# A change to a kernel

A Trainium2 kernel in raw Bass. Each change is traced through the code before it is run; then its result is given, and at the end why.

## The inputs

From the reference program:

~~~python
kernel_name = 'mk_seq_preln_d1_jaxref_r4_9ed6d1'
_drawn_inputs = setup_inputs
def setup_inputs(seed: int=0):
    np.random.seed(seed)
    _w = jnp.asarray
    def _L0_attn_setup():
        import jax, jax.numpy as jnp
        import numpy as np
        DIM = 256
        HEADS = 16
        DIM_HEAD = 64
        DIM_INNER = HEADS * DIM_HEAD
        def rms_norm(x, gamma):
            eps = 1e-12
            norm = jnp.maximum(jnp.linalg.norm(x, axis=-1, keepdims=True), eps)
            return x / norm * x.shape[-1] ** 0.5 * (gamma + 1.0)
        key = jax.random.key(seed)
        k1, k2, k3 = jax.random.split(key, 3)
        x = jax.random.normal(k1, (2, 512, DIM), dtype=jnp.float32)
        gamma = jnp.zeros((DIM,), dtype=jnp.float32)
        w_qkv = jax.random.normal(k2, (DIM, DIM_INNER * 3), dtype=jnp.float32) * DIM ** (-0.5)
        w_out = jax.random.normal(k3, (DIM_INNER, DIM), dtype=jnp.float32) * DIM_INNER ** (-0.5)
        return {'x': x, 'gamma': gamma, 'w_qkv': w_qkv, 'w_out': w_out}
    _L0_attn_in = _L0_attn_setup()
    def _L0_ffn_setup():
        import jax, jax.numpy as jnp
        import numpy as np
        NUM_EXPERTS = 8
        TOP_K = 2
        key = jax.random.key(seed)
        ks = jax.random.split(key, 4)
        B, S, H, F = (4, 1024, 256, 1024)
        x = jax.random.normal(ks[0], (B, S, H), dtype=jnp.float32)
        router_w = jax.random.normal(ks[1], (H, NUM_EXPERTS), dtype=jnp.float32) * 0.02
        w1 = jax.random.normal(ks[2], (H, F), dtype=jnp.float32) * 0.02
        b1 = jnp.zeros((F,), dtype=jnp.float32)
        w2 = jax.random.normal(ks[3], (F, H), dtype=jnp.float32) * 0.02
        b2 = jnp.zeros((H,), dtype=jnp.float32)
        return {'x': x, 'router_w': router_w, 'w1': w1, 'b1': b1, 'w2': w2, 'b2': b2}
    _L0_ffn_in = _L0_ffn_setup()
    _d = {'L0_attn_x': _L0_attn_in['x'], 'L0_attn_gamma': _L0_attn_in['gamma'], 'L0_attn_w_qkv': _L0_attn_in['w_qkv'], 'L0_attn_w_out': _L0_attn_in['w_out'], 'L0_ffn_router_w': _L0_ffn_in['router_w'], 'L0_ffn_w1': _L0_ffn_in['w1'], 'L0_ffn_b1': _L0_ffn_in['b1'], 'L0_ffn_w2': _L0_ffn_in['w2'], 'L0_ffn_b2': _L0_ffn_in['b2']}
    _x0 = _d['L0_attn_x']
    _d['L0_attn_x'] = jax.random.normal(jax.random.fold_in(jax.random.key(seed), 1), (8, 512, 256), dtype=_x0.dtype)
    del _x0
    return _d
def setup_inputs(seed=0):
    import zlib
    import numpy as np
    out = dict(_drawn_inputs(seed))
    spreads = {'L0_attn_gamma': (0.0, 0.416), 'L0_ffn_b1': (0.0, 0.1), 'L0_ffn_b2': (0.0, 0.1)}
    factors = {'L0_ffn_router_w': 8.0}
    for name, (base, spread) in spreads.items():
        noise = np.random.default_rng([zlib.crc32(name.encode()), seed]).standard_normal(out[name].shape)
        drawn = base * np.exp(spread * noise) if base else spread * noise
        out[name] = jnp.asarray(drawn.astype(out[name].dtype))
    for name, factor in factors.items():
        out[name] = (out[name] * factor).astype(out[name].dtype)
    return out
~~~

## The kernel

This version passes the check below. Parts that the changes do not touch are left out, as marked.

~~~python
from contextlib import ExitStack
import concourse.bass as bass
from concourse import mybir
F32 = mybir.dt.float32
F32R = mybir.dt.float32r
ALU = mybir.AluOpType
ACT = mybir.ActivationFunctionType
AX = mybir.AxisListType
P = 128
B, SEQ, D = 8, 512, 256
HEADS, DH = 16, 64
INNER = HEADS * DH
FF = 1024
EXPERTS = 8
TT = SEQ // P
KT = D // P
FT = FF // P
PAIRS = HEADS // 2
NPAIR = B * PAIRS
NHEAD = B * HEADS
NUNIT = 2 * NHEAD
# ... lines 22 to 32 left out
UP_SLOT = NUNIT
# ... lines 34 to 45 left out
def plan_aux():
    plan, index, place_of = {}, {}, []
    for step in range(FIRST_STEP, LAST_STEP + 1):
# ... lines 49 to 58 left out
        place = 2 if step < 11 else 1
# ... lines 60 to 75 left out
    for tile in range(TT):
        task = ("out", 2 * B - 1, tile)
        index[task] = len(index)
        last_out.append((index[task], 0, *task))
    return plan, index, place_of, last_out
def layer_kernel(nc, x, gamma_cols, w_qkv, w_out, router_w, w1, b1_cols, w2, b2_rows, ident, out):
    aux_at, aux_index, aux_place, last_out = plan_aux()
    x_v = x.rearrange("b (p t) d -> b p t d", t=TT)
    out_v = out.rearrange("b (p t) d -> b p t d", t=TT)
    x1_dram = nc.dram_tensor("x1_scratch", (B, P, TT, D), F32, kind="Internal").ap()
# ... lines 86 to 90 left out
    with ExitStack() as ctx:
        def sb(name, shape, dt, scope=ctx):
            return scope.enter_context(nc.sbuf_tensor(name, shape, dt))
        def sem(name):
            return ctx.enter_context(nc.semaphore(name))
        ps = ctx.enter_context(nc.psum_tensor("ps", [P, 8, 512], F32))
        wbig = [sb("wbig_hi", [P, KT * 3 * INNER], F32R), sb("wbig_lo", [P, KT * 3 * INNER], F32R)]
        wqkv = [w[:, :].rearrange("p (k n) -> p k n", k=KT) for w in wbig]
        w1s = [w[:, 0:KT * FF].rearrange("p (k n) -> p k n", k=KT) for w in wbig]
        w2s = [w[:, KT * FF:KT * FF + FT * D].rearrange("p (k n) -> p k n", k=FT) for w in wbig]
        identity = sb("identity", [P, P], F32)
        gain = sb("gain", [P, KT], F32)
        gamma_sb = sb("gamma_sb", [P, KT], F32)
        b1_sb = sb("b1_sb", [P, FT], F32)
        rw_sb = sb("rw_sb", [P, KT, EXPERTS], F32)
        rw_parts = sb("rw_parts", [P, KT, 2 * EXPERTS], F32R)
# ... lines 107 to 115 left out
        xin = sb("xin", [P, TT, D], F32)
        xres = sb("xres", [P, TT, D], F32)
        xn = sb("xn", [P, TT, D], F32)
        xT = [sb("xT_hi", [P, KT, SEQ], F32R), sb("xT_lo", [P, KT, SEQ], F32R)]
        QL, QH, KH, KL = range(4)
        nat = sb("nat", [P, 2, 4, SEQ], F32R)
        NPROB = 3
        prob = sb("prob", [P, NPROB, 1024], F32)
# ... lines 124 to 127 left out
        halves_out = sb("halves_out", [P, 2, 2, SEQ], F32, att)
        att_hi_v = sb("att_hi_v", [P, SEQ], F32, att)
        att_lo_v = sb("att_lo_v", [P, SEQ], F32, att)
        NATT = 7
        attT = [sb("attT_hi", [P, NATT, SEQ], F32R, att), sb("attT_lo", [P, NATT, SEQ], F32R, att)]
        negmax = sb("negmax", [P, 4, 2], F32, att)
# ... lines 134 to 143 stand in the diff
        f_y = sb("f_y", [P, 2, 2, D], F32, ffn)
        f_o = sb("f_o", [P, 2, TT, D], F32, ffn)
        r_logitT = sb("r_logitT", [2 * EXPERTS, SEQ], F32, ffn)
        r_half = sb("r_half", [P, TT, EXPERTS], F32, ffn)
        r_logit = sb("r_logit", [P, TT, EXPERTS], F32, ffn)
# ... lines 149 to 189 left out
        s_pt = sem("probabilities_transposed")
        s_pthi = sem("pT_hi_done")
        s_ptlo = sem("pT_lo_done")
# ... lines 193 to 198 left out
        s_auxfull = sem("aux_block_in_psum")
        s_auxhi = sem("aux_hi_done")
        s_aux = sem("aux_block_done")
        s_x1 = sem("x1_stored")
        s_fx1 = [sem(f"f_x1_loaded{i}") for i in range(3)]
# ... lines 204 to 215 left out
        s_hlo = sem("hidden_lo")
# ... lines 217 to 220 left out
        block = ctx.enter_context(nc.Block())
        def aux_bank(block_no):
            last = block_no - last_out[0][0]
            if last >= 0:
                return PS_LAST_OUT[last]
            return PS_AUX[aux_place[block_no]]
        N_CONST = 2
        N_CHUNKS = 12
        def weight_chunk(i):
# ... lines 230 to 234 left out
                c = slice((i - 6) * 4, (i - 6) * 4 + 4)
                return wout_v[:, c, :], [w[:, c, :].rearrange("p k n -> p (k n)") for w in wout]
            if i < 10:
                return w1_v[:, i - 8, :], [w[:, i - 8, :] for w in w1s]
            c = slice((i - 10) * 4, (i - 10) * 4 + 4)
# ... lines 240 to 248 stand in the diff
        def first_columns(g, w):
            return w[:, :, 0:2, g * P:(g + 1) * P] if g < 2 else w[:, :, 2, 0:2 * P]
        first_source = [first_columns(g, w_qkv.rearrange("(k p) (c n) -> p k c n", p=P, c=3)) for g in range(3)]
        first_parts = [[first_columns(g, w[:, :].rearrange("p (k c n) -> p k c n", k=KT, c=3)) for w in wbig]
                       for g in range(3)]
        def weight_stage(i):
            stage = stage_of[i]
            if stage < NPROB:
                whole = prob[:, stage, :]
# ... lines 258 to 264 left out
        def wait_weight_split(eng, i):
            if i in POOL_CHUNKS:
                eng.wait_ge(s_wlo_pool, POOL_CHUNKS.index(i) + 1)
            else:
                eng.wait_ge(s_wlo, i + 1 - sum(j < i for j in POOL_CHUNKS))
        def load_weight(sp, i):
            if nth_in_stage[i]:
                wait_weight_split(sp, max(j for j in range(i) if stage_of[j] == stage_of[i]))
            sp.dma_start(weight_stage(i), weight_chunk(i)[0]).then_inc(s_wload[stage_of[i]], 16)
        def weight_slots(slot):
            return slot_of_chunks.get(slot, [])
        def ln_task(slot):
            b, step = divmod(slot - LN_SLOT, SPB)
            return (b + 1, step) if step < 9 and 0 <= b + 1 <= B else None
# ... lines 279 to 284 stand in the diff
        def even_tile(n):
            t, u = divmod(n, 2)
            return [p[:, t % 2, :, u * P:(u + 1) * P].rearrange("p a (r q) -> p a r q", r=2) for p in pT]
        def v_slots(quad, t):
            return vbuf[:, quad % 2, t].rearrange("p (g h) (x d) -> p g (h x) d", g=2, x=2)
        def bank_blocks(bank):
            return ps[:, bank, :].rearrange("p (a q) -> p a q", a=2 * TT)
        def two_bank_blocks(bank):
            return ps[:, bank:bank + 2, :].rearrange("p r (a q) -> p a r q", a=2 * TT)
        @block.sync
        def _(sp):
            for t in range(TT):
                sp.dma_start(xin[:, t, :], x_v[0][:, t, :]).then_inc(s_x_first[t], 16)
            for k in range(KT):
                sp.dma_start(first_stage[0][:, k], first_source[0][:, k]).then_inc(s_first_load[0], 16)
            sp.dma_start(identity[:, :], ident).then_inc(s_const, 16)
            sp.dma_start(gamma_sb[:, :], gamma_cols).then_inc(s_const, 16)
            for k in range(KT):
                sp.dma_start(first_stage[1][:, k], first_source[1][:, k]).then_inc(s_first_load[1], 16)
            for k in range(KT):
                sp.dma_start(first_stage[2][:, k], first_source[2][:, k]).then_inc(s_first_load[2], 16)
            for i in range(7):
                load_weight(sp, i)
            sp.dma_start(b1_sb[:, :], b1_cols).then_inc(s_router, 16)
            for k in range(KT):
                sp.dma_start(rw_sb[:, k, :], rw_v[:, k, :]).then_inc(s_router, 16)
            def regroup(pair):
                src = halves_out[:, pair % 2]
                sp.wait_ge(s_halves, 2 * pair + 2)
                if pair >= 1:
                    sp.wait_ge(s_att, pair)
                sp.dma_start(att_hi_v[0:DH, :], src[0:DH, 0, :]).then_inc(s_merge, 16)
# ... lines 317 to 324 stand in the diff
                    else:
                        sp.wait_ge(s_xn, b + 1)
                    sp.dma_start(xin[:, :, :], x_v[b + 2]).then_inc(s_x, 16)
                if rel == 24 and b + 2 == B:
                    sp.wait_ge(s_xn, B - 1)
                    sp.wait_ge(s_x1, 16)
                    sp.dma_start(f_x1[0], x1_dram[0]).then_inc(s_fx1[0], 16)
                pair = (slot - 7) // 4
                if rel % 4 == 3 and 0 <= pair < NPAIR:
                    regroup(pair)
                if rel == 19 and 1 <= b < B:
                    sp.wait_ge(s_aux, aux_index[("out", 2 * b - 1, TT - 1)] + 1)
                    sp.dma_start(x1_dram[b - 1], xres[:, :, :]).then_inc(s_x1, 16)
                if rel == 20 and 0 <= b < B:
                    if b >= 1:
                        sp.wait_ge(s_x1, 16 * b)
                    sp.dma_start(xres[:, :, :], x_v[b]).then_inc(s_xres, 16)
# ... lines 342 to 355 stand in the diff
            sp.dma_start(x1_dram[B - 1], xres[:, :, :]).then_inc(s_x1, 16)
            sp.wait_ge(s_x1, 16 * B)
            load_x1(2)
            for c in range(B):
                store_out(c, 0)
                store_out(c, 1)
                if c + 3 < B:
                    load_x1(c + 3)
            for i in range(2):
                sp.wait_ge(s_out[i], 32 * (B // 2))
        @block.tensor
        def _(pe):
# ... lines 368 to 373 left out
            def scores(n):
                pair, tile = divmod(n, TT)
                if tile == 0:
                    pe.wait_ge(s_aux, aux_index[("k", pair)] + 1)
                if n == 0:
                    pe.wait_ge(s_q_first, 1)
                if n == 1:
                    pe.wait_ge(s_aux, aux_index[("q", 0)] + 1)
# ... lines 382 to 384 left out
                part = nat[:, pair % 2]
                for q_part, k_part in ((QH, KH), (QL, KH)):
                    for h in range(2):
                        rows = slice(h * DH, (h + 1) * DH)
                        pe.matmul(ps[:, PS_SCORE[n % 2] + h, :], part[rows, q_part, q0:q0 + P], part[rows, k_part, :],
                                  start=q_part == QH, stop=False)
                for h in range(2):
                    rows = slice(h * DH, (h + 1) * DH)
                    pe.matmul(ps[:, PS_SCORE[n % 2] + h, :], part[rows, QH, q0:q0 + P], part[rows, KL, :],
                              start=False, stop=True).then_inc(s_score, 1)
            def transpose_prob(n):
# ... lines 396 to 398 left out
                before_first, before_rest = aux_of(step - 1)
                before_rest = [block for block in before_rest if block[1] < 4]
                if n == 1:
                    pe.wait_ge(s_aux, aux_index[("v", 0, 1)] + 1)
                if n % 2:
                    if before_first:
                        pe.wait_ge(s_aux, before_first[-1][0] + 1)
                    elif n >= 2:
                        pe.wait_ge(s_ptlo, 2 * (n - 2) + 2)
                    if step >= 3:
                        pe.wait_ge(s_halves, step - 2)
                else:
                    if before_rest:
                        pe.wait_ge(s_aux, before_rest[-1][0] + 1)
                    if n >= 2:
                        pe.wait_ge(s_ptlo, 2 * (n - 2) + 2)
                for a in range(2 * TT):
                    for r in range(2):
                        rows = slice(r * DH, (r + 1) * DH)
                        ins = pe.transpose(ps[:, bank + r, a * DH:(a + 1) * DH],
                                           prob[rows, n % NPROB, a * P:(a + 1) * P], identity[rows, rows])
                        if a == 2 * TT - 1:
                            ins.then_inc(s_pt, 1)
# ... lines 422 to 431 stand in the diff
                                            pT[part][:, t % 2, h * TT + k, :], start=part == 0 and k == 0,
                                            stop=part == 1 and k == TT - 1)
                ins.then_inc(s_pv, 1)
            def aux(step, block_no, place, kind, *args):
                tile = 2 * step - 3 if place == 1 else 2 * step - 2
                same_bank = [j + 1 for j in range(block_no) if aux_bank(j) == aux_bank(block_no)]
                if place and 0 <= tile < NUNIT:
                    pe.wait_ge(s_ptlo, 2 * tile + (1 if place == 1 else 2))
                elif same_bank:
                    pe.wait_ge(s_aux, same_bank[-1])
                if kind in "qkv" and block_no >= 4:
                    pe.wait_ge(s_aux, max(j for (name, *_), j in aux_index.items() if name == "xt" and j < block_no) + 1)
                bank = ps[:, aux_bank(block_no), :]
                if kind == "xt":
                    b, k = args
# ... lines 447 to 457 left out
                elif kind in "qk":
                    pair, = args
                    base = (kind == "k") * INNER + pair % PAIRS * P
# ... lines 461 to 464 left out
                    elif pair == 2:
                        wait_weight_split(pe, 1 if kind == "q" else 3)
                    for k in range(KT):
                        if pair == 0:
                            pe.wait_ge(s_aux, aux_index[("xt", 0, k)] + 1)
                        ins = products(bank, [w[:, k, base:base + P] for w in wqkv],
                                       [v[:, k, :] for v in xT], k == 0, k == KT - 1)
                elif kind == "v":
                    quad, part = args
# ... lines 474 to 493 left out
                ins.then_inc(s_auxfull, 1)
            def wait_x2_split(c):
                if c == 0:
                    pe.wait_ge(s_aux, aux_index[("xt", B, KT - 1)] + 1)
# ... lines 498 to 524 left out
            def up(c, f):
                n = c * FT + f
                if n == 0:
                    wait_x2_split(0)
                    wait_weight_split(pe, 9)
                    pe.wait_ge(s_exp, 2 * NUNIT - 2)
# ... lines 531 to 536 left out
            def down(c, tile):
                part, t = divmod(tile, 2)
                if c >= 1 and t == 0:
                    pe.wait_ge(s_fy, 2 * (c - 1) + part + 1)
# ... lines 541 to 548 left out
            def keep_warm(count):
                for n in range(count):
                    pe.matmul(ps[:, PS_SCORE[1], :], pT[0][:, 0, 0, 0:P], pT[0][:, 0, 0:2, :], start=True, stop=True)
            pe.wait_ge(s_warm, 1)
            for step in range(FIRST_STEP, LAST_STEP + 1):
                keep_warm(WARM.get(step, 0))
                first, rest = aux_of(step)
                tail = 2 * step - UP_SLOT
                if 0 <= 2 * step - 3 < NUNIT:
                    transpose_prob(2 * step - 3)
                for n in (2 * step, 2 * step + 1):
                    if 0 <= n < NUNIT:
                        scores(n)
                if 0 <= 2 * step - 2 < NUNIT:
                    transpose_prob(2 * step - 2)
                for block_of_aux in first:
                    aux(step, *block_of_aux)
# ... lines 566 to 569 left out
                for block_of_aux in rest:
                    aux(step, *block_of_aux)
# ... lines 572 to 574 left out
            for c in range(B):
# ... lines 576 to 587 left out
                if c == 0:
                    pe.wait_ge(s_aux, len(aux_index))
# ... lines 590 to 592 left out
                    route(c + 1)
                down(c, 2)
                if c + 1 < B:
                    transpose_logits(c + 1)
                down(c, 3)
# ... lines 598 to 604 stand in the diff
                if kind == "xt":
                    b, k = args
                    if b == 0:
                        act.wait_ge(s_gain, 1)
                    scale = gain[:, k:k + 1] if b < B else 1.0
                    ins = act.activation(xT[0][:, k, :], bank, ACT.Copy, scale=scale)
                elif kind == "q":
                    pair, = args
                    if pair >= 2:
                        act.wait_ge(s_score, 2 * TT * (pair - 1))
                    start = P if pair == 0 else 0
                    if start:
                        act.activation(nat[:, 0, QH, 0:start], bank[:, 0:start], ACT.Copy, scale=SCALE)\
                            .then_inc(s_q_first_hi, 1)
                        act.wait_ge(s_q_first, 1)
                    ins = act.activation(nat[:, pair % 2, QH, start:], bank[:, start:], ACT.Copy, scale=SCALE)
                elif kind == "k":
                    pair, = args
                    ins = act.activation(nat[:, pair % 2, KH, :], bank, ACT.Copy)
                elif kind == "v":
                    quad, part = args
                    if part == 0 and quad >= 2:
                        act.wait_ge(s_pv, 4 * (quad - 1))
                    for t in range(2):
                        ins = act.activation(v_slots(quad, 2 * part + t)[:, :, 0::3, :],
                                             bank[:, t * D:(t + 1) * D].rearrange("p (g h d) -> p g h d", g=2, h=2),
                                             ACT.Copy)
                ins.then_inc(s_auxhi, 1)
            def x2_hi(c):
                act.wait_ge(s_fxt, c)
                act.activation(f_xT[0][c % 2][:, :, :], ps[:, PS_XT:PS_XT + 2, :], ACT.Copy).then_inc(s_fxthi, 1)
            def transposed_hi(n):
                t = n // 2
                act.wait_ge(s_pt, 2 * n + 2)
                if n % 2 == 0:
                    if t >= 2:
                        act.wait_ge(s_pv, t - 1)
                    act.activation(even_tile(n)[0], two_bank_blocks(PS_PT_EVEN), ACT.Copy).then_inc(s_pthi, 2)
                    return
                for r in range(2):
                    act.activation(odd_tiles(n)[r][0], bank_blocks(PS_PT_ODD + r), ACT.Copy).then_inc(s_pthi, 1)
            def exp(n):
                act.wait_ge(s_max, n + 1)
                if n >= NPROB:
                    act.wait_ge(s_pt, 2 * (n - NPROB) + 2)
                else:
                    wait_weight_split(act, max(i for i in range(N_CHUNKS) if stage_of[i] == n))
                for j in range(2):
                    act.activation(prob[:, n % NPROB, j * SEQ:(j + 1) * SEQ],
                                   ps[:, PS_SCORE[n % 2] + j, :], ACT.Exp,
                                   bias=negmax[:, n % 4, j:j + 1], accum_out=rowsum[:, n % 4, j:j + 1])\
                        .then_inc(s_exp, 1)
            def copy_halves(t):
                pair, part = divmod(t, 2)
                act.wait_ge(s_pv, t + 1)
                if part == 0 and pair >= 2:
                    act.wait_ge(s_merge, 64 * (pair - 1))
                if part == 0 and pair < 2:
                    wait_weight_split(act, 4 + pair)
                act.activation(halves_out[:, pair % 2, :, part * 2 * P:(part + 1) * 2 * P],
                               ps[:, PS_OUT, :].rearrange("p (h q) -> p h q", h=2), ACT.Copy).then_inc(s_halves, 1)
            def gelu(n):
# ... lines 667 to 669 left out
                act.activation(f_h[n % 3], ps[:, PS_UP[n % 2], :], ACT.Gelu_apprx_tanh,
                               bias=b1_sb[:, n % FT:n % FT + 1]).then_inc(s_gelu, 1)
            def split_weights(slot):
                if FIRST_SLOT + 2 <= slot < FIRST_SLOT + 5:
                    g = slot - FIRST_SLOT - 2
                    act.wait_ge(s_first_load[g], 16 * KT)
                    act.activation(first_parts[g][0], first_stage[g], ACT.Copy).then_inc(s_first_hi, 1)
                for i in weight_slots(slot):
# ... lines 678 to 691 stand in the diff
                if 0 <= 2 * step - UP_SLOT < TAIL_UPS:
# ... lines 693 to 698 stand in the diff
                if 0 <= 2 * step - UP_SLOT < TAIL_UPS:
                    gelu(2 * step + 1 - UP_SLOT)
            def copy_logits(c):
                act.wait_ge(s_frm, c + 1)
                act.activation(r_logitT[:, :], ps[0:2 * EXPERTS, PS_ROUTER, :], ACT.Copy).then_inc(s_flt, 1)
# ... lines 704 to 716 left out
        @block.gpsimd
        def _(pool):
# ... lines 719 to 721 left out
            def powers(n):
                pool.wait_ge(s_var, n + 1)
                pool.tensor_tensor(ln_pow[:, :, :], ln_var[:, :, :], halves[:, :, :], ALU.pow).then_inc(s_pow, 1)
            def times(dst, src, scalar):
                return pool.tensor_scalar(dst, src, scalar, 1.0, ALU.mult, ALU.mult)
            def hidden_hi(n):
# ... lines 728 to 733 left out
                pool.tensor_scalar(f_hT[0][:, f, :], f_h[n % 3], 1.0, 1.0, ALU.mult, ALU.mult)\
                    .then_inc(s_hhi, 1)
            def normalise_prob(n):
                pool.wait_ge(s_inv, n + 1)
                for j in range(2):
                    p = prob[:, n % NPROB, j * SEQ:(j + 1) * SEQ]
                    times(p, p, rowinv[:, n % 4, j:j + 1]).then_inc(s_prob, 1)
            def attention_out(pair):
                pool.wait_ge(s_merge, 64 * (pair + 1))
                pool.tensor_tensor(att_hi_v[:, :], att_hi_v[:, :], att_lo_v[:, :], ALU.add).then_inc(s_head, 1)
                pool.wait_ge(s_head, pair + 1)
                if pair >= NATT:
                    pool.wait_ge(s_aux, aux_index[("out", (pair - NATT) // 4, TT - 1)] + 1)
                times(attT[0][:, pair % NATT, :], att_hi_v[:, :], 1.0).then_inc(s_atthi, 1)
                pool.wait_ge(s_atthi, pair + 1)
                pool.tensor_tensor(attT[1][:, pair % NATT, :], att_hi_v[:, :], attT[0][:, pair % NATT, :],
                                   ALU.subtract).then_inc(s_att, 1)
            for step in range(FIRST_STEP, LAST_STEP + 1):
                if step == -4:
                    pool.wait_ge(s_xn_first, TT)
                    for g in (1, 2):
                        pool.wait_ge(s_first_hi, g + 1)
                        pool.tensor_tensor(first_parts[g][1], first_stage[g], first_parts[g][0], ALU.subtract)\
# ... lines 757 to 770 stand in the diff
                            hi_part, lo_part = weight_chunk(i)[1]
                            pool.tensor_tensor(lo_part, weight_stage(i), hi_part, ALU.subtract)\
# ... lines 773 to 784 stand in the diff
        def _(dve):
            chain = [0]
            def link(ins):
                chain[0] += 1
                ins.then_inc(s_dve, 1)
                dve.wait_ge(s_dve, chain[0])
            dve.memset(pT[0][:, 0, 0:2, :].bitcast(F32), 0.0).then_inc(s_warm, 1)
            def statistics_step(src, t, last):
                ins = dve.bn_stats(ln_stats[:, t, :], src)
                if last:
                    link(ins)
                    for tile in range(TT):
                        ins = dve.bn_aggr(ln_mv[:, tile, :], ln_stats[:, tile, :])
                    link(ins)
                    dve.tensor_copy(ln_var[:, 0, :], ln_mv[:, :, 1])
                    dve.tensor_scalar(ln_var[:, 1, :], ln_mv[:, :, 1], LN_EPS, None, ALU.add).then_inc(s_var, 1)
            def attention_scale():
                root = float(D) ** 0.5
                link(dve.scalar_tensor_tensor(ln_norm[:, 0, :], ln_std, root, ln_rstd,
                                              ALU.mult, ALU.mult))
                link(dve.tensor_scalar(ln_norm[:, 1, :], ln_norm[:, 0, :], RMS_EPS, None, ALU.max))
                link(dve.reciprocal(ln_norm[:, 2, :], ln_norm[:, 1, :]))
                link(dve.scalar_tensor_tensor(ln_scale[:, :], ln_rstd, root, ln_norm[:, 2, :],
                                              ALU.mult, ALU.mult))
            def normalise(dst, src, t, scale):
                return dve.tensor_scalar(dst, src, ln_mv[:, t, 0:1], scale[:, t:t + 1], ALU.subtract, ALU.mult)
            def lo(dst, full, hi, scale=None):
                if scale is None:
                    return dve.tensor_tensor(dst, full, hi, ALU.subtract)
                return dve.scalar_tensor_tensor(dst, full, scale, hi, ALU.mult, ALU.subtract)
            def aux_done(block_no, place, kind, *args):
                bank = ps[:, aux_bank(block_no), :]
                if kind == "out":
                    half, tile = args
                    dve.wait_ge(s_auxfull, block_no + 1)
                    if half % 2 == 0:
                        dve.wait_ge(s_xres, 16 * (half // 2 + 1))
                    else:
                        dve.wait_ge(s_aux, aux_index[("out", half - 1, tile)] + 1)
# ... lines 824 to 834 stand in the diff
                    ins = lo(xT[1][:, k, :], bank, xT[0][:, k, :], scale)
                elif kind == "q":
                    part = nat[:, args[0] % 2]
                    start = P if args[0] == 0 else 0
                    ins = lo(part[:, QL, start:], bank[:, start:], part[:, QH, start:], SCALE)
                elif kind == "k":
                    part = nat[:, args[0] % 2]
                    ins = lo(part[:, KL, :], bank, part[:, KH, :])
                else:
                    quad, part = args
                    for t in range(2):
                        slots = v_slots(quad, 2 * part + t)
                        ins = lo(slots[:, :, 1:3, :],
# ... lines 848 to 854 stand in the diff
                statistics_step(f_x1[c % 3][:, t, :], t, t == TT - 1)
            def ffn_normalise(c):
                dve.wait_ge(s_pow, B + c + 1)
                if c >= 2:
                    dve.wait_ge(s_fxt, c - 1)
                for t in range(TT):
                    ins = normalise(f_x2[:, t, :], f_x1[c % 3][:, t, :], t, ln_rstd)
                ins.then_inc(s_fx2, 1)
            def ffn_split(c):
                dve.wait_ge(s_fxthi, c)
                lo(f_xT[1][c % 2][:, :, :], ps[:, PS_XT:PS_XT + 2, :], f_xT[0][c % 2][:, :, :]).then_inc(s_fxtlo, 1)
            def transposed_lo(n):
                if n % 2 == 0:
                    hi_part, lo_part = even_tile(n)
                    dve.wait_ge(s_pthi, 2 * n + 2)
                    lo(lo_part, two_bank_blocks(PS_PT_EVEN), hi_part).then_inc(s_ptlo, 2)
                    return
                for r in range(2):
                    hi_part, lo_part = odd_tiles(n)[r]
                    dve.wait_ge(s_pthi, 2 * n + r + 1)
                    lo(lo_part, bank_blocks(PS_PT_ODD + r), hi_part).then_inc(s_ptlo, 1)
            def row_max(n):
                dve.wait_ge(s_score, 2 * n + 2)
                dve.tensor_reduce(negmax[:, n % 4, :], ps[:, PS_SCORE[n % 2]:PS_SCORE[n % 2] + 2, :],
# ... lines 879 to 882 left out
            def hidden_lo(n):
                dve.wait_ge(s_hhi, n + 1)
                lo(f_hT[1][:, n % FT, :], f_h[n % 3], f_hT[0][:, n % FT, :]).then_inc(s_hlo, 1)
            def slot_tasks(slot):
# ... lines 887 to 900 stand in the diff
                    xb = xin[:, :, :]
                    if step == 0 and b == B:
                        dve.wait_ge(s_fx1[0], 16)
                    elif step == 0 and b >= 1:
# ... lines 905 to 909 left out
                    elif step == 6 and b == B:
                        ffn_normalise(0)
# ... lines 912 to 914 left out
                    elif step == 8 and b == B:
                        dve.wait_ge(s_router, 16 * (KT + 1))
                        link(dve.tensor_copy(rw_parts[:, :, 0:EXPERTS], rw_sb[:, :, :]))
                        link(lo(rw_parts[:, :, EXPERTS:], rw_sb[:, :, :], rw_parts[:, :, 0:EXPERTS]))
                    elif step in (6, 8) and b < B:
# ... lines 920 to 924 left out
                            ins.then_inc(s_xn, 1)
                        if step == 8 and b == 0:
                            dve.wait_ge(s_const, 16 * N_CONST)
                            dve.tensor_scalar(gain[:, :], gamma_sb[:, :], 1.0, None, ALU.add).then_inc(s_gain, 1)
# ... lines 929 to 950 stand in the diff
                link(dve.tensor_copy(r_half[:, :, :], logits[:, :, EXPERTS:]))
                link(dve.tensor_tensor(r_logit[:, :, :], logits[:, :, 0:EXPERTS], r_half[:, :, :], ALU.add))
                link(dve.tensor_reduce(r_max[:, :], r_logit[:, :, :], AX.X, ALU.max))
                dve.tensor_tensor(r_shift[:, :, :], r_logit[:, :, :],
                                  r_max[:, :].unsqueeze(2).broadcast_to((P, TT, EXPERTS)),
                                  ALU.subtract).then_inc(s_frs, 1)
            def routing_weight(c):
                dve.wait_ge(s_fre, c + 1)
                link(dve.reduce_sum(r_sum[:, :], r_exp[:, :, :], AX.X))
                link(dve.reciprocal(r_inv[:, :], r_sum[:, :]))
                link(dve.tensor_tensor(r_prob[:, :, :], r_exp[:, :, :],
                                       r_inv[:, :].unsqueeze(2).broadcast_to((P, TT, EXPERTS)), ALU.mult))
                for t in range(TT):
                    ins = dve.max(r_top[:, t, :], r_prob[:, t, :])
                link(ins)
                link(dve.tensor_tensor(r_tsum[:, :], r_top[:, :, 0], r_top[:, :, 1], ALU.add))
                link(dve.reciprocal(r_tinv[:, :], r_tsum[:, :]))
                link(dve.tensor_tensor(r_pair[:, :, :], r_top[:, :, 0:2],
                                       r_tinv[:, :].unsqueeze(2).broadcast_to((P, TT, 2)), ALU.mult))
                link(dve.tensor_tensor(r_weight[:, c % 2, :], r_pair[:, :, 0], r_pair[:, :, 1], ALU.add))
            def finish(c, part):
                if c == 0 and part == 0:
                    dve.wait_ge(s_b2, 16)
                dve.wait_ge(s_down, 2 * c + part + 1)
                if part == 0 and c >= 2:
                    dve.wait_ge(s_out[c % 2], 32 * (c // 2))
                y = f_y[:, part]
                dve.tensor_tensor(y, ps[:, PS_DOWN[part], :].rearrange("p (t d) -> p t d", t=2),
                                  b2_sb[:, :].unsqueeze(1).broadcast_to((P, 2, D)), ALU.add).then_inc(s_fy, 1)
                dve.wait_ge(s_fy, 2 * c + part + 1)
                for t in range(2):
                    tile = 2 * part + t
                    ins = dve.scalar_tensor_tensor(f_o[:, c % 2, tile, :], y[:, t, :],
                                                   r_weight[:, c % 2, tile:tile + 1],
                                                   f_x1[c % 3][:, tile, :], ALU.mult, ALU.add)
                ins.then_inc(s_fo, 1)
            for c in range(B):
# ... lines 988 to 1000 stand in the diff
                if c + 1 < B:
                    ffn_split(c + 1)
                if c + 2 < B:
                    for t in range(TT):
                        ffn_stats(c + 2, t)
                    ffn_normalise(c + 2)
# ... lines 1007 to 1012 left out
def kernel(**inputs):
# ... lines 1014 to 1017 left out
    arrays = {
        "x": get("L0_attn_x"),
        "gamma_cols": np.ascontiguousarray(get("L0_attn_gamma").reshape(KT, P).T),
# ... lines 1021 to 1031 left out
    args = [nc.dram_tensor(k, v.shape, mybir.dt.from_np(v.dtype), kind="ExternalInput").ap()
            for k, v in arrays.items()]
    out = nc.dram_tensor("out_y", (B, SEQ, D), F32, kind="ExternalOutput").ap()
    layer_kernel(nc, *args, out)
    result = run_bass_kernel_spmd(nc, [arrays], core_ids=[0])
    return result.results[0]["out_y"]
~~~

## The check

Each version is built for the chip and then run in the instruction-level simulator with its race detector on. The run must end, and the outputs must be finite and agree with the reference within bounds. A version can fail by a data race, a semaphore race, a deadlock, NaN or inf, wrong values, a read of memory that it has not written, or a refusal by the build. The simulator fills memory that was never written with NaN and refuses most reads of bytes that still belong to an earlier tile. The race detector takes semaphore waits and drains, with what follows from them, as order. Queue order serves between TensorE's matmuls and transposes, except in the row-tile case below; on another engine it does not order a compute instruction's write after an earlier compute instruction's read, whatever the distance. It also counts as data races, when nothing orders them, two engines on one PSUM bank and 32-partition quadrant, reads included; two matmuls from different row tiles of one tiling mode into one bank and quadrant; and two Pool instructions in which different Q7 cores both read or both write the same 16 partitions, the cores being counted from each operand's start partition. A wait on an engine's compute instruction covers its earlier compute instructions. Most reads of SBUF or PSUM bytes last written under another tensor's name are refused, padding included.

## Change 1, to the kernel above

~~~diff
--- before.py
+++ after.py
@@ -134,10 +134,10 @@
         rowsum = sb("rowsum", [P, 4, 2], F32, att)
         rowinv = sb("rowinv", [P, 4, 2], F32, att)
         att.close()
-        f_x1 = [xin[:, :, :], prob[:, 0, :].rearrange("p (t d) -> p t d", t=TT), xres[:, :, :]]
+        f_x1 = [xin[:, :, :], prob[:, 2, :].rearrange("p (t d) -> p t d", t=TT), xres[:, :, :]]
         f_x2 = xn
         f_xT = [(xT[0], nat[:, 0, 0:2]), (xT[1], nat[:, 0, 2:4])]
-        f_h = [prob[:, 1, 0:SEQ], prob[:, 1, SEQ:2 * SEQ], prob[:, 2, 0:SEQ]]
+        f_h = [prob[:, 1, 0:SEQ], prob[:, 1, SEQ:2 * SEQ], prob[:, 0, 0:SEQ]]
         f_hT = [p[:, :, :, :].rearrange("p a k q -> p (a k q)").rearrange("p (f q) -> p f q", f=FT) for p in pT]
         ffn = ctx.enter_context(ExitStack())
         b2_sb = sb("b2_sb", [P, D], F32, ffn)
@@ -240,9 +240,9 @@
             return w2_v[:, c, :], [w[:, c, :].rearrange("p k n -> p (k n)") for w in w2s]
         stage_of = [0, 1, 2, 3, 4, 5] + [3] * (N_CHUNKS - 6)
         nth_in_stage = [stage_of[:i].count(stage_of[i]) for i in range(N_CHUNKS)]
-        POOL_CHUNKS = (0, 1, 2, 3, 4, 5, 6, 7, 8, 9, 10, 11)
+        POOL_CHUNKS = (0, 1, 2, 3, 4, 5, 6, 7)
         slot_of_chunks = {-6: [0, 1], -4: [2], 1: [3], 3: [4], 5: [5], 6: [6], 10: [7]}
-        slot_of_chunks.update({NUNIT - 6: [8], NUNIT - 4: [9], NUNIT - 2: [10], NUNIT + 2: [11]})
+        slot_of_chunks.update({NUNIT - 6: [8], NUNIT - 4: [9], NUNIT: [10], NUNIT + 2: [11]})
         HIDDEN_SLOTS = [UP_SLOT + 2, UP_SLOT + 3]
         first_stage = [v[:, :].rearrange("p (k c n) -> p k c n", k=KT, c=2) for v in (att_hi_v, att_lo_v)]
         first_stage.append(xres[:, 0:2, :])
@@ -279,6 +279,12 @@
         def aux_of(step):
             blocks = aux_at.get(step, [])
             return [block for block in blocks if block[1] == 1], [block for block in blocks if block[1] > 1]
+        def turned_blocks(step):
+            return [block for block in aux_of(step)[1] if block[2] == "xt"]
+        def split_by_vector(kind, *args):
+            return kind == "xt" and args[1] == KT - 1 and 1 <= args[0] < B
+        def late_blocks(step):
+            return [block for block in aux_of(step)[1] if block[2] != "xt"]
         def odd_tiles(n):
             t, u = divmod(n, 2)
             return [[p[:, t % 2, :, u * P + r * DH:u * P + (r + 1) * DH] for p in pT] for r in range(2)]
@@ -317,8 +323,13 @@
                 sp.dma_start(att_hi_v[DH:P, :], src[DH:P, 1, :]).then_inc(s_merge, 16)
                 sp.dma_start(att_lo_v[0:DH, :], src[DH:P, 0, :]).then_inc(s_merge, 16)
                 sp.dma_start(att_lo_v[DH:P, :], src[0:DH, 1, :]).then_inc(s_merge, 16)
+            def load_x1(c):
+                sp.dma_start(f_x1[c % 3], x1_dram[c]).then_inc(s_fx1[c % 3], 16)
             for slot in range(FIRST_SLOT, LAST_SLOT + 1):
                 b, rel = divmod(slot, SPB)
+                if slot == UP_SLOT + 1:
+                    sp.wait_ge(s_pt, 2 * NUNIT - 2)
+                    load_x1(1)
                 if rel == 24 and b + 2 < B:
                     if b + 1 == 0:
                         sp.wait_ge(s_xn_first, TT)
@@ -342,14 +353,10 @@
                 for i in weight_slots(slot - 1):
                     if 6 < i + 1 < N_CHUNKS:
                         load_weight(sp, i + 1)
-            def load_x1(c):
-                sp.dma_start(f_x1[c % 3], x1_dram[c]).then_inc(s_fx1[c % 3], 16)
             def store_out(c, part):
                 sp.wait_ge(s_fo, 2 * c + part + 1)
                 sp.dma_start(out_v[c][:, 2 * part:2 * part + 2], f_o[:, c % 2, 2 * part:2 * part + 2])\
                     .then_inc(s_out[c % 2], 16)
-            sp.wait_ge(s_pt, 2 * NUNIT)
-            load_x1(1)
             sp.wait_ge(s_pv, STEPS)
             sp.dma_start(b2_sb[:, :], b2_rows).then_inc(s_b2, 16)
             sp.wait_ge(s_aux, aux_index[("out", 2 * B - 1, TT - 1)] + 1)
@@ -422,10 +429,12 @@
             def weighted_values(t):
                 pair = t // 2
                 quad = pair // 2
-                pe.wait_ge(s_ptlo, 4 * t + 4)
+                pe.wait_ge(s_pthi, 4 * t + 4)
                 pe.wait_ge(s_aux, aux_index[("v", quad, 1)] + 1)
                 for h in range(2):
                     for part in range(2):
+                        if h == 0 and part == 1:
+                            pe.wait_ge(s_ptlo, 4 * t + 4)
                         for k in range(TT):
                             ins = pe.matmul(ps[:, PS_OUT, h * 2 * P:(h + 1) * 2 * P],
                                             vbuf[:, quad % 2, k, pair % 2 * 2 + h, :],
@@ -598,7 +607,7 @@
         @block.scalar
         def _(act):
             def aux_hi(block_no, place, kind, *args):
-                if kind == "out":
+                if kind == "out" or split_by_vector(kind, *args):
                     return
                 act.wait_ge(s_auxfull, block_no + 1)
                 bank = ps[:, aux_bank(block_no), :]
@@ -678,14 +687,16 @@
                     wait_weight_loaded(act, i)
                     act.activation(weight_chunk(i)[1][0], weight_stage(i), ACT.Copy).then_inc(s_whi, 1)
             for step in range(FIRST_STEP, LAST_STEP + 1):
-                for block_of_aux in aux_of(step - 1)[1]:
+                for block_of_aux in late_blocks(step - 1):
                     aux_hi(*block_of_aux)
                 if 0 <= 2 * step - 3 < NUNIT:
                     transposed_hi(2 * step - 3)
-                if 0 <= 2 * step - 2 < NUNIT:
+                if 0 <= 2 * step - 2 < NUNIT and step != 1:
                     transposed_hi(2 * step - 2)
                 if 0 <= 2 * step < NUNIT:
                     exp(2 * step)
+                if step == 1:
+                    transposed_hi(0)
                 split_weights(2 * step)
                 for block_of_aux in aux_of(step)[0]:
                     aux_hi(*block_of_aux)
@@ -693,6 +704,8 @@
                     gelu(2 * step - UP_SLOT)
                 if 0 <= step - 2 < STEPS:
                     copy_halves(step - 2)
+                for block_of_aux in turned_blocks(step):
+                    aux_hi(*block_of_aux)
                 if 0 <= 2 * step + 1 < NUNIT:
                     exp(2 * step + 1)
                 split_weights(2 * step + 1)
@@ -757,14 +770,14 @@
                             .then_inc(s_first_lo_pool, 1)
                 if 0 <= 2 * step - 1 < NUNIT:
                     normalise_prob(2 * step - 1)
+                task = ln_task(2 * step - 1)
+                if task and task[1] == 4:
+                    powers(task[0])
                 if step % 2 == 0 and 0 <= step // 2 - 2 < NPAIR:
                     attention_out(step // 2 - 2)
                 if 0 <= 2 * step < NUNIT:
                     normalise_prob(2 * step)
                 for slot in (2 * step, 2 * step + 1):
-                    task = ln_task(slot)
-                    if task and task[1] == 4:
-                        powers(task[0])
                     for i in weight_slots(slot):
                         if i in POOL_CHUNKS:
                             pool.wait_ge(s_whi, i + 1)
@@ -773,12 +786,13 @@
                                 .then_inc(s_wlo_pool, 1)
                     if slot in HIDDEN_SLOTS:
                         hidden_hi(HIDDEN_SLOTS.index(slot))
-            attention_out(NPAIR - 1)
             for c in range(B):
                 for f in range(len(HIDDEN_SLOTS) if c == 0 else 0, FT):
+                    if c == 0 and f == len(HIDDEN_SLOTS):
+                        powers(B + 1)
+                    if c == 0 and f == TT:
+                        attention_out(NPAIR - 1)
                     hidden_hi(c * FT + f)
-                    if c == 0 and f == TT:
-                        powers(B + 1)
                 if c + 2 < B:
                     powers(B + c + 2)
         @block.vector
@@ -824,11 +838,13 @@
                     dve.tensor_tensor(xres[:, tile, :], bank[:, 0:D], xres[:, tile, :], ALU.add)\
                         .then_inc(s_aux, 1)
                     return
-                hi_no = sum(1 for k in range(block_no + 1) if aux_kind[k] != "out")
+                hi_no = sum(1 for task in list(aux_index)[:block_no + 1]
+                            if task[0] != "out" and not split_by_vector(*task))
                 if (kind, *args) == ("q", 0):
                     dve.wait_ge(s_q_first_hi, 1)
                     lo(nat[:, 0, QL, 0:P], bank[:, 0:P], nat[:, 0, QH, 0:P], SCALE).then_inc(s_q_first, 1)
-                dve.wait_ge(s_auxhi, hi_no)
+                if not split_by_vector(kind, *args):
+                    dve.wait_ge(s_auxhi, hi_no)
                 if kind == "xt":
                     k = args[1]
                     scale = gain[:, k:k + 1] if args[0] < B else None
@@ -848,7 +864,9 @@
                                  bank[:, t * D:(t + 1) * D].rearrange("p (g h d) -> p g h d", g=2, h=2),
                                  slots[:, :, 0::3, :])
                 ins.then_inc(s_aux, 1)
-            aux_kind = [task[0] for task in aux_index]
+            def input_hi(block_no, place, kind, b, k):
+                dve.wait_ge(s_auxfull, block_no + 1)
+                link(dve.tensor_scalar(xT[0][:, k, :], ps[:, aux_bank(block_no), :], gain[:, k:k + 1], None, ALU.mult))
             def ffn_stats(c, t):
                 if t == 0:
                     dve.wait_ge(s_fx1[c % 3], 16 * (c // 3 + 1))
@@ -887,14 +905,17 @@
                 if slot == FIRST_SLOT + 4:
                     dve.wait_ge(s_first_hi, 1)
                     lo(first_parts[0][1], first_stage[0], first_parts[0][0]).then_inc(s_first_lo, 1)
-                if slot in HIDDEN_SLOTS:
-                    hidden_lo(HIDDEN_SLOTS.index(slot))
                 for i in weight_slots(slot):
                     if i in POOL_CHUNKS:
                         continue
                     dve.wait_ge(s_whi, i + 1)
                     hi_part, lo_part = weight_chunk(i)[1]
                     lo(lo_part, weight_stage(i), hi_part).then_inc(s_wlo, 1)
+                if slot in HIDDEN_SLOTS:
+                    if slot == HIDDEN_SLOTS[0]:
+                        for t in range(TT):
+                            ffn_stats(1, t)
+                    hidden_lo(HIDDEN_SLOTS.index(slot))
                 task = ln_task(slot)
                 if task:
                     b, step = task
@@ -929,22 +950,33 @@
             for step in range(FIRST_STEP, LAST_STEP + 2):
                 if 0 <= 2 * step - 1 < NUNIT:
                     row_inverse(2 * step - 1)
-                for block_of_aux in aux_of(step - 1)[1]:
-                    aux_done(*block_of_aux)
+                for block_of_aux in late_blocks(step - 1):
+                    if block_of_aux[1] < 4:
+                        aux_done(*block_of_aux)
                 if 0 <= 2 * step - 3 < NUNIT:
                     transposed_lo(2 * step - 3)
                 if 0 <= 2 * step < NUNIT:
                     row_max(2 * step)
-                if 0 <= 2 * step - 2 < NUNIT:
+                if 0 <= 2 * step - 2 < NUNIT and step != 1:
                     transposed_lo(2 * step - 2)
                 if 0 <= 2 * step + 1 < NUNIT:
                     row_max(2 * step + 1)
+                if step == 1:
+                    for block_of_aux in late_blocks(0):
+                        if block_of_aux[1] == 4:
+                            aux_done(*block_of_aux)
+                    transposed_lo(0)
                 if 0 <= 2 * step < NUNIT:
                     row_inverse(2 * step)
                 for block_of_aux in aux_of(step)[0]:
                     aux_done(*block_of_aux)
                 slot_tasks(2 * step)
                 slot_tasks(2 * step + 1)
+                for block_of_aux in turned_blocks(step):
+                    if split_by_vector(*block_of_aux[2:]):
+                        input_hi(*block_of_aux)
+                for block_of_aux in turned_blocks(step):
+                    aux_done(*block_of_aux)
             def routing_shift(c):
                 dve.wait_ge(s_frt, c + 1)
                 logits = ps[:, PS_ROUTER, 0:TT * 2 * EXPERTS].rearrange("p (t e) -> p t e", t=TT)
@@ -988,13 +1020,10 @@
                 first = len(HIDDEN_SLOTS) if c == 0 else 0
                 for f in range(first, FT):
                     hidden_lo(c * FT + f)
-                    if c == 0 and f in (2, 3):
-                        for t in (0, 1):
-                            ffn_stats(1, 2 * (f - 2) + t)
-                    if c == 0 and f == 4:
+                    if c == 0 and f == TT - 1:
+                        ffn_normalise(1)
                         routing_shift(0)
                 if c == 0:
-                    ffn_normalise(1)
                     for block_of_out in last_out:
                         aux_done(*block_of_out)
                     routing_weight(0)
~~~

### Trace

1. Hunks in order.
   - `f_x1[1]` moves to `prob[:, 2]`, `f_h[2]` to `prob[:, 0, 0:SEQ]`.
   - `POOL_CHUNKS` ends at 7; chunk 10 moves from slot 254 to 256.
   - New helpers `turned_blocks`, `split_by_vector`, `late_blocks`.
   - `load_x1(1)` moves into the SP loop at slot 257, with wait `s_pt >= 510`.
   - `weighted_values` waits `s_pthi`, then `s_ptlo` before the low part.
   - ACT skips hi for `xt(b,1)`, b 1..7; runs other turned xt blocks in their own step; delays `transposed_hi(0)` past `exp(2)`.
   - Pool: `powers` uses `ln_task(2 * step - 1)`; `attention_out(63)` and `powers(9)` move among the `hidden_hi` calls.
   - DVE: new `hi_no`, `input_hi`, `ffn_stats(1)` in slot 258, reordered blocks, earlier `routing_shift(0)` and `ffn_normalise(1)`.

2. Can the DMA into `prob[:, 2]` meet attention? Units use `n % 3`: 253→1, 254→2, 255→0. PE transposes in ascending order, two `s_pt` each, so `s_pt >= 510` means unit 254 is transposed, after its exp and its normalisation. Slot 2 has no later unit. The source `x1_dram[1]` was stored at slot 83, and SP has since waited `s_x1 >= 112` at slot 244. Ordered.

3. Can `gelu(2)` overwrite unit 255 in `prob[:, 0]`? `gelu(2)` comes at step 129 at the earliest. In that step ACT first runs `transposed_hi(255)`, which waits `s_pt >= 512`, the end of the last read of that slot. The wait precedes the gelu, so the write is ordered. `gelu(0)` and `gelu(1)` stay in `prob[:, 1]`, covered by unit 253.

4. Chunk counts: for chunk 8, `i + 1 - 8` = 1; for 9, 10 and 11 the targets are 2, 3 and 4. DVE increments `s_wlo` once each at slots 250, 252, 256 and 258, after `s_whi >= i + 1`. SP loads 9 at slot 251 (`s_wlo >= 1`), 10 at 253 (2), 11 at 257 (3). ACT's read of the stage precedes its `s_whi`, so the reload covers both readers. The low write follows ACT's hi write, whose ordering after the PE's old reads carries over. Chunk 10's later slot only delays it.

5. Do those waits close a cycle? At step 125 ACT runs `exp(250)` before `split_weights(250)`; `exp(250)` needs `row_max(250)`, which DVE issues before `slot_tasks(250)`. At slot 251 SP first does `regroup(61)`, needing `s_halves >= 124` from `copy_halves(123)` at ACT step 125. At slot 257 SP needs unit 254 transposed, which is PE step 128, and DVE's chunk 10 at step 128. All point backwards.

6. `weighted_values(t)`: an even unit adds 2 to `s_pthi` and an odd one 1 + 1, so `4 * t + 4` covers units 2t and 2t+1. At t = 0 that is 4, and `s_ptlo >= 4` comes before the first low matmul. For h = 1 the wait has already passed. `PS_OUT` reuse still rests on `s_halves >= step - 2` in the odd transpose. The first matmul reads only ACT's hi part and `vbuf`, whose `s_aux` wait remains.

7. Step 1 reorder: ACT `exp(2)` needs `row_max(2)`, issued by DVE before the delayed `transposed_lo(0)`. `row_max(3)` needs `scores(3)`, which PE issues before `transpose_prob(0)`. `row_inverse(2)` follows. Place-4 blocks are done only from `late_blocks(0)`; the plan deciding whether another step holds one is left out. The existing PE filter `block[1] < 4` fits a place-4 block at step 0.

8. Turned blocks: PE issues `rest` in the same step, after `s_ptlo` of unit 2·step−2, whose `transposed_lo` precedes the turned loop on DVE. ACT reaches them before `exp(2 * step + 1)`, and PE's `rest` does not need that exp. Both engines keep the order first, turned, then late; the numeric `s_aux` waits need that to match block numbers, which the omitted plan fixes.

9. `input_hi`: DVE waits `s_auxfull`, writes `xT[0][:, 1]` from PSUM, then `link` waits before `lo` reads it. Old PE reads of `xT` precede the transpose that raised `s_auxfull`. Both `aux_hi` and `hi_no` leave these seven blocks out, so `s_auxhi` still counts correctly. The operand is fp32 PSUM into SBUF with a per-partition scalar, legal on VectorE: the Trainium skill's PSUM page lets it read PSUM. The block must lie in `rest`; its place is in left-out lines.

10. Pool `powers`: only odd slots are now asked, one step later. `LN_SLOT` is left out; an even value would skip every call. For batch 0 the call must also precede the step −4 wait on `s_xn_first`, so its slot must be at most −11. SP's wait for the first normalisation at slot −8 suits an LN start near 17, giving slot 17 − 28 = −11, step −5. That is consistent, not proved. DVE needs `s_pow` at most two slots later, the same step, and Pool waits there only on earlier DVE work.

11. Tail: `ffn_stats(1)` in slot 258 waits `s_fx1[1] >= 16` from slot 257 and raises `s_var` to 10. `powers(9)` precedes `hidden_hi(2)`; DVE takes `ffn_normalise(1)` after `hidden_lo(3)`. Its `ln_var` overwrite follows the `s_pow >= 9` wait of `ffn_normalise(0)`, and links order the statistics buffers. `f_x2` was read by the `xt(B, k)` transposes, whose completion DVE already took in.

12. `attention_out(63)` now follows `hidden_hi(3)`, so PE must issue `up(2)` and `up(3)` before the last outputs. `routing_shift(0)` after `hidden_lo(3)` needs ACT's logits copy not to sit behind `gelu(7)`, if that gelu waits for `hidden_lo(4)`. `TAIL_UPS` and these tail orders are left out. `f == TT` agrees with four tail ups; no cycle is shown.

13. The printed lines show no fault. The remaining risk is a hang through `LN_SLOT`, the block plan or the tail order. The riskiest new access is the early DMA into `prob[:, 2]`, closed by `sp.wait_ge(s_pt, 2 * NUNIT - 2)`; the next is `gelu(2)` into `prob[:, 0]`, closed by `transposed_hi(255)`. The forecast is a pass.

Verdict before the run: it passes the check (chance of passing: 69 in 100).

### Result

The version failed with a data race.

~~~text
PsumBankConflict: PSUM bank conflict (core 0): PE WRITE(ps) and the earlier DVE READ(ps) both use PSUM bank 5, partitions 0-31, and nothing orders them: the earlier instruction is DVE instruction #43 and engine PE is only synchronized with DVE instructions through #42.
Prior Instruction I-18614 : DVE TensorTensor wait:S[pT_hi_done]>=4 out=[dt.float32r@pT_lo_set+192:[[4096, 128], [256, 8], [1, 64]]] in=[dt.float32@ps_set+2560:[[4096, 128], [1, 512]], dt.float32r@pT_hi_set+192:[[4096, 128], [256, 8], [1, 64]]] op=AluOpType.subtract  update:S[pT_lo_done]++1
Current Instruction I-776 :  PE Matmult wait:S[aux_block_done]>=8 out=[dt.float32@ps_set+2560:[[4096, 128], [1, 256]]] in=[dt.float32r@pT_hi_set:[[4096, 128], [1, 256]], dt.float32r@vbuf_set:[[4096, 128], [1, 128]]] start_tensor_calc=True stop_tensor_calc=False tile_size=(128, 128) tile_position=(0, 0) 
~~~

## Trying a fix

PE is the current writer: `weighted_values(0)`, whose `s_aux >= 8` guards `vbuf`, starts in bank 5 (offset 2560 / 512). DVE #43 is the prior reader; its `s_pthi >= 4` and pT offset 192 identify `transposed_lo(1)`, r = 1. So `PS_OUT` is also `PS_PT_ODD + 1`. ACT raises `s_pthi` to 4 before DVE reads that bank, and the reader itself raises `s_ptlo` from 3 to 4. Change 1 set this off by replacing the opening `s_ptlo` wait with `pe.wait_ge(s_pthi, 4 * t + 4)`. PE must have `s_ptlo >= 4 * t + 4` before its first write, including the high part for h = 0. Restoring that wait at the head covers every t; the inner wait comes too late and becomes redundant.

~~~diff
--- before.py
+++ after.py
@@ -430,10 +430,8 @@
                 pair = t // 2
                 quad = pair // 2
-                pe.wait_ge(s_pthi, 4 * t + 4)
+                pe.wait_ge(s_ptlo, 4 * t + 4)
                 pe.wait_ge(s_aux, aux_index[("v", quad, 1)] + 1)
                 for h in range(2):
                     for part in range(2):
-                        if h == 0 and part == 1:
-                            pe.wait_ge(s_ptlo, 4 * t + 4)
                         for k in range(TT):
                             ins = pe.matmul(ps[:, PS_OUT, h * 2 * P:(h + 1) * 2 * P],
~~~

The full low count now precedes the first write to bank 5, so DVE's last read of the odd block is ordered, and ACT's read follows through DVE's wait on `s_pthi`. The sequence is the one in the passing kernel, and `transposed_lo(2 * t + 1)` does not need `weighted_values(t)`, so no new cycle is expected. The remaining risk is a fault hidden later, in the turned blocks, the Pool order or the tail. Chance of passing: 82 in 100.

The patched version passed the check.

The run confirms that the head wait removes the reported conflict and that no other fault shows in the simulator; the patched version was not run on a chip. It cures the fault by real order. It gives up one part of the change, the `weighted_values` hunk, and with it the overlap of the first high-part matmuls with DVE's low subtracts. The patched version is change 1 with that hunk taken back in full, so the run tested the other hunks together; none of them was run by itself.

## Why change 1 failed

The rule that decides the case, in the check and on the Trainium skill's PSUM page, is that two engines may not use one PSUM bank and quadrant unordered. Before the change, the opening `s_ptlo` wait did two duties: it covered the high and low operands, and it kept the first write to `PS_OUT` behind DVE's last read of the odd tile. On a chip (not run) that page gives `PSUM_COLLISION`, and mostly wrong data for the reader, where the two accesses meet in time; the matmul could also overwrite probabilities not yet read.

The trace in hindsight. Step 6 went wrong. It checked what the first matmul reads, "reads only ACT's hi part and `vbuf`", and left the old wait's duty for the written bank unexamined.

The same step cited the clue: "`PS_OUT` reuse still rests on `s_halves >= step - 2` in the odd transpose". An odd transpose has reason to wait for `copy_halves`, the reader of `PS_OUT`, if it writes that bank. The other direction, matmul after the odd tile's readers, then needed a check.

A bank count points the same way. `PS_SCORE[n % 2] + h` spans four banks, `two_bank_blocks(PS_PT_EVEN)` two and `PS_PT_ODD + r` two. If these are disjoint, all 8 of `ps` are used and `PS_OUT` must share one.

Step 13's "The printed lines show no fault" falls with it, as does its choice of riskiest access. The other hunks of the change stay in the patched version.

To carry over. When a matmul's wait is weakened to the semaphore of one reader of a PSUM bank, check the bank it writes as well as its operands: every other engine's earlier access to that bank, in the quadrants that the matmul writes, must be covered before the first write.
